# A change to a kernel

A Trainium2 kernel in Tile for eight cores. Each change is traced through the code before it is run; then its result is given, and at the end why.

## The inputs

From the reference program:

~~~python
kernel_name = 'mk_rec_standalone_d1_rec_r8_e3acd2'
_drawn_inputs = setup_float32
def setup_float32(seed: int=0):
    np.random.seed(seed)
    _w = jnp.asarray
    def _rec_inputs():
        import jax
        import jax.numpy as jnp
        _rk = jax.random.key(0)
        r_x0 = -0.000292821 + 1.00034 * jax.random.normal(jax.random.fold_in(_rk, 1), (512, 32, 64), jnp.float32)
        return r_x0
    r_x0 = _rec_inputs()
    def _L0_rec_setup():
        import jax, jax.numpy as jnp
        import numpy as np
        BATCH, FIELD, EMB = (256, 32, 64)
        LAYER_SIZES = [64, 64, 64]
        OUT_DIM = 1
        FINAL_DIM = sum(LAYER_SIZES)
        def _cin_layer(W, b, xk, x0):
            return jnp.einsum('ohm,bhd,bmd->bod', W, xk, x0) + b[None, :, None]
        key = jax.random.key(0)
        ks = jax.random.split(key, 10)
        inp = {'x0': jax.random.normal(ks[0], (BATCH, FIELD, EMB), dtype=jnp.float32), 'W1': jax.random.normal(ks[1], (LAYER_SIZES[0], FIELD, FIELD), dtype=jnp.float32) * 0.05, 'b1': jax.random.normal(ks[2], (LAYER_SIZES[0],), dtype=jnp.float32) * 0.05, 'W2': jax.random.normal(ks[3], (LAYER_SIZES[1], LAYER_SIZES[0], FIELD), dtype=jnp.float32) * 0.05, 'b2': jax.random.normal(ks[4], (LAYER_SIZES[1],), dtype=jnp.float32) * 0.05, 'W3': jax.random.normal(ks[5], (LAYER_SIZES[2], LAYER_SIZES[1], FIELD), dtype=jnp.float32) * 0.05, 'b3': jax.random.normal(ks[6], (LAYER_SIZES[2],), dtype=jnp.float32) * 0.05, 'W_out': jax.random.normal(ks[7], (FINAL_DIM, OUT_DIM), dtype=jnp.float32) * 0.05, 'b_out': jax.random.normal(ks[8], (OUT_DIM,), dtype=jnp.float32) * 0.05}
        return inp
    _L0_rec_all = _L0_rec_setup()
    _L0_rec_in = {k: v for k, v in _L0_rec_all.items() if k in ('W1', 'b1', 'W2', 'b2', 'W3', 'b3', 'W_out', 'b_out')}
    del _L0_rec_all
    return {'r_x0': r_x0, 'L0_rec_W1': _L0_rec_in['W1'], 'L0_rec_b1': _L0_rec_in['b1'], 'L0_rec_W2': _L0_rec_in['W2'], 'L0_rec_b2': _L0_rec_in['b2'], 'L0_rec_W3': _L0_rec_in['W3'], 'L0_rec_b3': _L0_rec_in['b3'], 'L0_rec_W_out': _L0_rec_in['W_out'], 'L0_rec_b_out': _L0_rec_in['b_out']}
def setup_float32(seed=0):
    import zlib
    import numpy as np
    out = dict(_drawn_inputs(seed))
    spreads = {}
    factors = {'L0_rec_b2': 6.441}
    for name, (base, spread) in spreads.items():
        noise = np.random.default_rng([zlib.crc32(name.encode()), seed]).standard_normal(out[name].shape)
        drawn = base * np.exp(spread * noise) if base else spread * noise
        out[name] = jnp.asarray(drawn.astype(out[name].dtype))
    for name, factor in factors.items():
        out[name] = (out[name] * factor).astype(out[name].dtype)
    return out
def setup_inputs():
    return {k: jnp.asarray(v).astype(jnp.bfloat16) for k, v in setup_float32(0).items()}
~~~

## The kernel

This version passes the check below.

~~~python
from concourse import bass, mybir
BF = mybir.dt.bfloat16
F32 = mybir.dt.float32
ALU = mybir.AluOpType
ACTF = mybir.ActivationFunctionType
def input_shard_spec():
    return {"r_x0": (("core_a", "core_b", "hbm"), None, None)}
def kernel(tc, ins, outs):
    nc = tc.nc
    x = ins["r_x0"]
    W1, W2, W3 = ins["L0_rec_W1"], ins["L0_rec_W2"], ins["L0_rec_W3"]
    b1, b2, b3 = ins["L0_rec_b1"], ins["L0_rec_b2"], ins["L0_rec_b3"]
    wo, bo = ins["L0_rec_W_out"], ins["L0_rec_b_out"]
    out = outs[0]
    PE, DVE, ACT, POOL = nc.tensor, nc.vector, nc.scalar, nc.gpsimd
    with (
        tc.sbuf_pool(name="sb", bufs=1) as sb,
        tc.psum_pool(name="pe", bufs=2) as pe,
        tc.psum_pool(name="pm", bufs=4) as pm,
        tc.tile_pool(name="dr", bufs=1, space=bass.MemoryType.DRAM) as dr,
    ):
        X = sb.tile([128, 1024], BF, name="X")
        xv = x[:, :, :].rearrange("(b q) h d -> (q h) b d", q=4)
        Xd = [dr.tile([128, 512], BF, name=f"Xd{c}") for c in range(2)]
        W3s = sb.tile([64, 2048], BF, name="W3s")
        W1s = sb.tile([64, 1024], BF, name="W1s")
        W2x = sb.tile([64, 4096], BF, name="W2x")
        wcol = sb.tile([64, 3], BF, name="wcol")
        bcol = sb.tile([64, 3], BF, name="bcol")
        b2d = sb.tile([128, 1], BF, name="b2d")
        w1d = sb.tile([128, 1], BF, name="w1d")
        boc = sb.tile([64, 1], BF, name="boc")
        XB = sb.tile([128, 4, 1024], BF, name="XB")
        XA = [sb.tile([128, 4, 1024], BF, name=f"XA{t}") for t in range(2)]
        F = [sb.tile([128, 4, 1024], BF, name=f"F{t}") for t in range(4)]
        XX = sb.tile([128, 1024], BF, name="XX")
        cols = [slice(512 * c, 512 * c + 512) for c in range(2)]
        def view(t, rows, off, dims):
            a = t[rows]
            return bass.AP(a.tensor, a.offset + off, [a.ap[0]] + dims)
        I32 = sb.tile([128, 32], BF, name="I32")
        I24 = sb.tile([128, 2, 24], BF, name="I24")
        I2 = sb.tile([128, 64], BF, name="I2")
        I2h = sb.tile([128, 64], BF, name="I2h")
        S64 = sb.tile([128, 64], BF, name="S64")
        I4 = mybir.dt.int32
        D1 = sb.tile([128, 64], I4, name="D1")
        E1 = sb.tile([128, 32], I4, name="E1")
        E2 = sb.tile([128, 64], I4, name="E2")
        E3 = sb.tile([128, 1], I4, name="E3")
        D2 = sb.tile([128, 64], F32, name="D2")
        ge = sb.tile([128, 64], F32, name="ge")
        one1 = sb.tile([128, 1], F32, name="one1")
        mkh = sb.tile([128, 2], BF, name="mkh")
        mk1 = sb.tile([128, 1], F32, name="mk1")
        B2 = sb.tile([128, 2], BF, name="B2")
        BD = sb.tile([128, 2], F32, name="BD")
        mask4 = sb.tile([128, 4], BF, name="mask4")
        c64 = sb.tile([64, 32], F32, name="c64")
        L = sb.tile([128, 256], BF, name="L")
        RA = sb.tile([128, 2, 128], BF, name="RA")
        def load_x(c, eng):
            eng.dma_start(
                out=X[:, cols[c]].rearrange("p (b d) -> p b d", d=64), in_=xv[:, 8 * c : 8 * c + 8, :],
            )
        def load_xb(q, c, eng):
            eng.dma_start(
                out=XB[:, q, cols[c]],
                in_=Xd[c][32 * q + 16 : 32 * q + 32, :].unsqueeze(0).to_broadcast([8, 16, 512]),
            )
        def load_xa(t, q, c, eng):
            eng.dma_start(
                out=XA[t][:, q, cols[c]],
                in_=X[32 * q + 8 * t : 32 * q + 8 * t + 8, cols[c]].unsqueeze(1).to_broadcast([8, 16, 512]),
            )
        SP, AQ = nc.sync, nc.scalar
        order = tc.manual_schedule()
        order.__enter__()
        I32v = I32[:].rearrange("p (f i) -> p f i", f=2)
        ALL = slice(0, 128)
        o64 = slice(0, 64)
        w1v = W1s[:].rearrange("o (i j) -> o i j", j=32)
        w1t = W1s[:].rearrange("o (i j) -> o j i", j=32)
        mine = sb.tile([2, 32], BF, name="mine")
        every = sb.tile([2, 8, 32], BF, name="every")
        warm = sb.tile([128, 512], BF, name="warm")
        LT = sb.tile([128, 2, 128], BF, name="LT")
        AH = sb.tile([128, 4, 64], BF, name="AH")
        AR = sb.tile([128, 4, 64], BF, name="AR")
        GH = sb.tile([64, 512], BF, name="GH")
        GDH = sb.tile([64, 128], BF, name="GDH")
        SH = sb.tile([64, 2, 16, 24], BF, name="SH")
        DH = sb.tile([128, 64], BF, name="DH")
        V3m = sb.tile([128, 32], BF, name="V3m")
        V3s = sb.tile([64, 34], BF, name="V3s")
        V3v = V3s[:].rearrange("o (h k) -> o h k", h=2)
        SW = sb.tile([128, 16, 17], BF, name="SW")
        SWf = SW[:].rearrange("p i j -> p (i j)")
        GO = sb.tile([128, 256], BF, name="GO")
        GOv = GO[:].rearrange("p (a b) -> p a b", a=16)
        GR = sb.tile([128, 2, 4, 16], BF, name="GR")
        SS = sb.tile([128, 16, 24], BF, name="SS")
        GDU = sb.tile([128, 2, 4, 2, 16], BF, name="GDU")
        gduv = GDU[:].rearrange("p z r f c -> p z (r f c)")
        DU = sb.tile([128, 2, 64], BF, name="DU")
        C4 = sb.tile([128, 4], BF, name="C4")
        CB = sb.tile([64, 2], F32, name="CB")
        t1 = sb.tile([64, 1], F32, name="t1")
        t2 = sb.tile([64, 1], F32, name="t2")
        t3 = sb.tile([64, 1], F32, name="t3")
        Hs = [sb.tile([128, 2, 512], BF, name=f"Hs{c}") for c in range(2)]
        P = [sb.tile([128, 2, 512], BF, name=f"P{c}") for c in range(2)]
        load_x(0, SP)
        AQ.dma_start(out=W1s[:], in_=W1[:, :, :].rearrange("o a b -> o (a b)"))
        SP.dma_start(out=Xd[0][:].rearrange("p (b d) -> p b d", d=64), in_=xv[:, 0:8, :])
        AQ.dma_start(out=W3s[:], in_=W3[:, :, :].rearrange("o a b -> o (a b)"))
        SP.dma_start(out=W2x[:, 0:2048], in_=W2[:, :, :].rearrange("o a b -> o (a b)"))
        load_x(1, AQ)
        DVE.memset(warm[:], 0.0)
        for t, step in ((D1, -1), (D2, -2)):
            POOL.iota(
                t[:], pattern=[[step, 64]], base=128, channel_multiplier=1, allow_small_or_imprecise_dtypes=True
            )
        POOL.dma_start(out=wcol[:], in_=wo[:, :].rearrange("(t o) u -> o (t u)", o=64))
        POOL.dma_start(out=bcol[:, 0:1], in_=b1[:].unsqueeze(1))
        cc_cm = tc.collective(replica_groups=[list(range(8))], shared_outs=[every[:]], sems=1)
        cc = cc_cm.__enter__()
        (recv,) = cc.sems
        w_ps = pm.tile([128, 512], F32, name="w_ps", tag="m")
        def fill(n):
            for _ in range(n):
                PE.matmul(w_ps[:], lhsT=warm[:, 0:128], rhs=warm[:], start=True, stop=True)
        fill(5)
        DVE.tensor_scalar(out=E1[:], in0=D1[:, 0:32], scalar1=31, scalar2=None, op0=ALU.bitwise_and)
        DVE.tensor_scalar(out=I32[:], in0=E1[:], scalar1=0.0, scalar2=None, op0=ALU.is_equal)
        DVE.tensor_copy(I24[:, :, 0:16], I32v)
        DVE.tensor_copy(I24[:, :, 16:24], I32v[:, :, 0:8])
        for t in range(2):
            DVE.tensor_tensor(
                out=L[:, 128 * t : 128 * t + 128].rearrange("p (f s i) -> p f s i", f=2, s=4),
                in0=I32v.unsqueeze(2).to_broadcast([128, 2, 4, 16]),
                in1=view(I24, ALL, 4 * t + 1, [[24, 2], [1, 4], [1, 16]]), op=ALU.add,
            )
        DVE.memset(L[:, 248:256], 0.0)
        DVE.tensor_scalar(out=one1[:], in0=D1[:, 0:1], scalar1=248.0, scalar2=None, op0=ALU.is_ge)
        lt_ps = pm.tile([128, 2, 128], F32, name="lt_ps", tag="m")
        for t in range(2):
            PE.matmul(
                lt_ps[:, t, :], lhsT=L[0:32, 128 * t : 128 * t + 128],
                rhs=I32[0:32, :].unsqueeze(1).to_broadcast([32, 4, 32]), start=True, stop=True,
            )
        ACT.mul(LT[:], lt_ps[:], -1.0)
        fill(1)
        DVE.tensor_scalar(out=E2[:], in0=D1[:], scalar1=63, scalar2=None, op0=ALU.bitwise_and)
        DVE.tensor_scalar(out=E3[:], in0=D1[:, 0:1], scalar1=1, scalar2=None, op0=ALU.bitwise_and)
        DVE.tensor_scalar(out=I2[:], in0=E2[:], scalar1=0.0, scalar2=None, op0=ALU.is_equal)
        DVE.tensor_scalar(out=I2h[:], in0=I2[:], scalar1=0.5, scalar2=None, op0=ALU.mult)
        DVE.tensor_copy(
            RA[:].rearrange("p t (a b) -> p (t a) b", b=16), I32[:, 0:16].unsqueeze(2).to_broadcast([128, 16, 16])
        )
        for kh in range(2):
            DVE.tensor_scalar(
                out=mkh[:, kh : kh + 1], in0=E3[:], scalar1=float(kh), scalar2=None, op0=ALU.is_equal
            )
        DVE.tensor_scalar(out=ge[:], in0=D2[:], scalar1=128.0, scalar2=None, op0=ALU.is_ge)
        DVE.scalar_tensor_tensor(out=S64[:], in0=D2[:], scalar=129.0, in1=ge[:], op0=ALU.is_le, op1=ALU.mult)
        def square(c, t, q):
            e = pe.tile([128, 512], F32, name="ea", tag="ea")
            PE.matmul(
                e[:], lhsT=L[32 * q : 32 * q + 32, 128 * (t - 2) : 128 * (t - 2) + 128],
                rhs=X[32 * q : 32 * q + 32, cols[c]], start=True, stop=True,
            )
            if t == 2:
                ACT.activation(F[t][:, q, cols[c]], e[:], ACTF.Square)
            else:
                ACT.activation(F[t][0:121, q, cols[c]], e[0:121, :], ACTF.Square, bias=one1[0:121, :])
        def spread(c, q):
            e = pe.tile([128, 512], F32, name="ed", tag="ed")
            PE.matmul(
                e[:], lhsT=RA[32 * q : 32 * q + 32, 1, :], rhs=X[32 * q : 32 * q + 32, cols[c]],
                start=True, stop=True,
            )
            DVE.tensor_tensor(out=F[1][:, q, cols[c]], in0=e[:], in1=XB[:, q, cols[c]], op=ALU.mult)
        def product(c, t, q):
            DVE.tensor_tensor(
                out=F[t][:, q, cols[c]], in0=XA[t][:, q, cols[c]], in1=XB[:, q, cols[c]], op=ALU.mult
            )
        def xx(c):
            POOL.tensor_tensor(out=XX[:, cols[c]], in0=X[:, cols[c]], in1=X[:, cols[c]], op=ALU.mult)
        accs = {}
        def form_tile(key, c, A, t, first=False, last=False):
            kk = 121 if t == 3 else 128
            if first:
                accs[key] = [pm.tile([128, 512], F32, name="acc", tag="m") for _ in range(2)]
            for q in range(4):
                PE.matmul(
                    accs[key][q // 2][64 * (q % 2) : 64 * (q % 2) + 64, :],
                    lhsT=A[0:kk, t, :], rhs=F[t][0:kk, q, cols[c]], start=first, stop=last,
                )
        def form_small(key, c, wt, src, last=False):
            for q in range(4):
                PE.matmul(
                    accs[key][q // 2][64 * (q % 2) : 64 * (q % 2) + 64, :],
                    lhsT=wt[32 * q : 32 * q + 32, :], rhs=src[32 * q : 32 * q + 32, cols[c]],
                    start=False, stop=last,
                )
        def h_out(c):
            for j in range(2):
                ACT.copy(Hs[c][:, j, :], accs["h", c][j][:])
        def r_out(c):
            for j in range(2):
                DVE.tensor_tensor(out=P[c][:, j, :], in0=accs["r", c][j][:], in1=Hs[c][:, j, :], op=ALU.mult)
        for q in range(4):
            load_xa(0, q, 0, POOL)
        for q in range(4):
            load_xb(q, 0, SP)
        xx(0)
        POOL.dma_start(out=Xd[1][:], in_=X[:, cols[1]])
        for q in range(4):
            load_xa(0, q, 1, SP)
        POOL.dma_start(out=w1d[64:128, :], in_=wo[0:64, :])
        for q in range(4):
            load_xa(1, q, 1, POOL)
        for q in range(4):
            load_xb(q, 1, SP)
        POOL.memset(GDU[:], 0.0)
        POOL.dma_start(out=b2d[:], in_=b2[:].unsqueeze(1).unsqueeze(2).to_broadcast([64, 2, 1]))
        xx(1)
        def sym_off(eng):
            eng.tensor_tensor(
                out=GH[:, 0:256].rearrange("o (a b) -> o a b", a=16),
                in0=w1v[:, 0:16, 16:32], in1=w1t[:, 0:16, 16:32], op=ALU.add,
            )
        sym_off(DVE)
        for j0, n in ((0, 16), (16, 8)):
            DVE.tensor_tensor(
                out=SH[:, :, :, j0 : j0 + n],
                in0=view(W1s, o64, 0, [[16 * 33, 2], [32, 16], [1, n]]),
                in1=view(W1s, o64, 0, [[16 * 33, 2], [1, 16], [32, n]]), op=ALU.add,
            )
        square(0, 2, 0)
        square(0, 2, 1)
        fill(1)
        for f in range(2):
            DVE.tensor_copy(
                GH[:, 256:512].rearrange("o (t f s i) -> o f t s i", t=2, f=2, s=4)[:, f],
                view(SH, o64, 384 * f + 1, [[4, 2], [1, 4], [25, 16]]),
            )
        for f in range(2):
            DVE.memset(GH[:, 384 + 64 * f + 56 : 384 + 64 * f + 64], 0.0)
        DVE.tensor_scalar(out=GH[:, 504:505], in0=bcol[:, 0:1], scalar1=2.0, scalar2=None, op0=ALU.mult)
        DVE.tensor_copy(
            GDH[:].rearrange("o (r i) -> o r i", r=4),
            W1s[:, 0:1024:33].unsqueeze(1).to_broadcast([64, 4, 32]),
        )
        square(0, 2, 2)
        square(0, 2, 3)
        fill(1)
        v3_ps = pm.tile([128, 16], F32, name="v3_ps", tag="m")
        for k0 in range(16):
            PE.matmul(
                v3_ps[:, k0 : k0 + 1], lhsT=W3s[:, k0 : k0 + 127 * 16 + 1 : 16], rhs=wcol[:, 2:3],
                start=True, stop=True,
            )
        DVE.tensor_copy(V3v[:, :, 16:17], wcol[:, 1:2].unsqueeze(1).to_broadcast([64, 2, 1]))
        DVE.tensor_tensor(
            out=V3m[:].rearrange("p (h k) -> p h k", h=2),
            in0=v3_ps[:].unsqueeze(1).to_broadcast([128, 2, 16]),
            in1=mkh[:].unsqueeze(2).to_broadcast([128, 2, 16]), op=ALU.mult,
        )
        square(0, 3, 0)
        square(0, 3, 1)
        fill(2)
        ah_ps = pm.tile([128, 4, 64], F32, name="ah_ps", tag="m")
        for t in range(4):
            PE.matmul(
                ah_ps[:, t, :], lhsT=GH[:, 128 * t : 128 * t + 128],
                rhs=(I2 if t < 2 else I2h)[0:64, :], start=True, stop=True,
            )
        ACT.copy(AH[:], ah_ps[:])
        v3t_ps = pm.tile([64, 32], F32, name="v3t_ps", tag="m")
        PE.matmul(v3t_ps[:], lhsT=S64[:], rhs=V3m[:], start=True, stop=True)
        DVE.tensor_copy(V3v[:, :, 0:16], v3t_ps[:].rearrange("o (h k) -> o h k", h=2))
        DVE.tensor_copy(
            W2x[:, 2048:4096].rearrange("o (h m) -> o h m", m=32)[:, :, 0:16],
            W2x[:, 0:2048].rearrange("o (h m) -> o h m", m=32)[:, :, 16:32],
        )
        square(0, 3, 2)
        square(0, 3, 3)
        fill(2)
        dh_ps = pm.tile([128, 64], F32, name="dh_ps", tag="m")
        PE.matmul(dh_ps[:], lhsT=GDH[:], rhs=I2[0:64, :], start=True, stop=False)
        for t in range(2):
            PE.matmul(dh_ps[:], lhsT=LT[:, t, :], rhs=AH[:, 2 + t, :], start=False, stop=(t == 1))
        product(0, 0, 0)
        DVE.tensor_copy(DH[:], dh_ps[:])
        product(0, 0, 1)
        def fold_mm(j):
            q_ps = pm.tile([128, 8, 34], F32, name=f"q_ps{j}", tag="m")
            for i in range(8):
                m = 8 * j + i
                PE.matmul(q_ps[:, i, :], lhsT=W2x[:, m : m + 127 * 32 + 1 : 32], rhs=V3s[:], start=True, stop=True)
            return q_ps
        def fold_sw(j, q_ps):
            ms = slice(8 * j, 8 * j + 8)
            DVE.tensor_copy(SW[0:64, ms, :], q_ps[0:64, :, 0:17])
            DVE.tensor_copy(SW[64:128, ms, :], q_ps[64:128, :, 17:34])
        def fold_go(j, q_ps):
            ms = slice(8 * j, 8 * j + 8)
            ACT.copy(GOv[0:64, ms, :], q_ps[0:64, :, 17:33])
            ACT.copy(GOv[64:128, :, ms].rearrange("p a b -> p b a"), q_ps[64:128, :, 0:16])
        q0 = fold_mm(0)
        square(1, 2, 0)
        square(1, 2, 1)
        q1 = fold_mm(1)
        fold_go(0, q0)
        fold_sw(0, q0)
        fold_sw(1, q1)
        fold_go(1, q1)
        product(0, 0, 2)
        product(0, 0, 3)
        form_tile(("h", 0), 0, AH, 2, first=True)
        spread(0, 0)
        spread(0, 1)
        form_tile(("h", 0), 0, AH, 3)
        square(1, 2, 2)
        square(1, 2, 3)
        form_small(("h", 0), 0, DH[:], XX)
        spread(0, 2)
        spread(0, 3)
        form_tile(("h", 0), 0, AH, 0)
        square(1, 3, 0)
        square(1, 3, 1)
        for j0, n in ((0, 16), (16, 8)):
            DVE.tensor_tensor(
                out=SS[:, :, j0 : j0 + n], in0=SW[:, :, 0:n],
                in1=SW[:, 0:n, 0:16].rearrange("p i j -> p j i"), op=ALU.add,
            )
        DVE.tensor_copy(GR[:], view(SS, ALL, 1, [[4, 2], [1, 4], [25, 16]]))
        DVE.memset(GR[:, 1, 3, 8:16], 0.0)
        DVE.tensor_scalar(out=GR[64:128, 1, 3, 8:9], in0=w1d[64:128, :], scalar1=2.0, scalar2=None, op0=ALU.mult)
        form_tile(("h", 0), 0, AH, 1, last=True)
        h_out(0)
        square(1, 3, 2)
        square(1, 3, 3)
        for f in range(2):
            ps = slice(64 * f, 64 * f + 64)
            POOL.tensor_copy(GDU[ps, 0, :, f, :], SWf[ps, 0:272:18].unsqueeze(1).to_broadcast([64, 4, 16]))
            POOL.tensor_copy(GDU[ps, 1, :, f, :], SWf[ps, 16:272:17].unsqueeze(1).to_broadcast([64, 4, 16]))
        POOL.dma_start(out=bcol[:, 1:2], in_=b2[:].unsqueeze(1))
        POOL.dma_start(out=bcol[:, 2:3], in_=b3[:].unsqueeze(1))
        POOL.dma_start(out=boc[:], in_=bo[:].unsqueeze(1).to_broadcast([64, 1]))
        ar_ps = pm.tile([128, 2, 64], F32, name="ar_ps", tag="m")
        for t in range(2):
            PE.matmul(ar_ps[:, t, :], lhsT=GO[:, 128 * t : 128 * t + 128], rhs=I2[:], start=True, stop=True)
        ACT.copy(AR[:, 0:2, :], ar_ps[:])
        ar2_ps = pm.tile([128, 2, 64], F32, name="ar2_ps", tag="m")
        for t in range(2):
            for f in range(2):
                ps = slice(64 * f, 64 * f + 64)
                PE.matmul(
                    ar2_ps[ps, t, :], lhsT=GR[ps, t, :, :].rearrange("p s i -> p (s i)"), rhs=I2h[ps, :],
                    start=True, stop=True,
                )
        ACT.copy(AR[:, 2:4, :], ar2_ps[:])
        for q in range(2):
            product(1, 0, q)
        form_tile(("h", 1), 1, AH, 2, first=True)
        du_ps = pe.tile([128, 2, 64], F32, name="du_ps", tag="ed")
        PE.matmul(du_ps[:, 1, :], lhsT=gduv[:, 1, :], rhs=I2[:], start=True, stop=True)
        PE.matmul(du_ps[:, 0, :], lhsT=gduv[:, 0, :], rhs=I2[:], start=True, stop=False)
        for t in range(2):
            PE.matmul(du_ps[:, 0, :], lhsT=LT[:, t, :], rhs=AR[:, 2 + t, :], start=False, stop=(t == 1))
        DVE.tensor_copy(DU[:], du_ps[:])
        form_tile(("h", 1), 1, AH, 3)
        form_small(("h", 1), 1, DH[:], XX)
        c_ps = pe.tile([128, 1], F32, name="c_ps", tag="ed")
        for r in range(4):
            PE.matmul(c_ps[32 * r : 32 * r + 32, :], lhsT=V3m[:], rhs=b2d[:], start=True, stop=True)
        for t in (B2, BD):
            POOL.memset(t[:], 0.0)
            POOL.memset(t[0:64, 0:1], 1.0)
            POOL.memset(t[64:128, 1:2], 1.0)
        POOL.memset(mask4[:], 0.0)
        for q in range(4):
            POOL.memset(mask4[32 * q : 32 * q + 32, q : q + 1], 1.0)
        POOL.memset(c64[:], 64.0)
        POOL.tensor_tensor(out=t1[:], in0=wcol[:, 1:2], in1=bcol[:, 1:2], op=ALU.mult)
        POOL.tensor_tensor(out=t2[:], in0=wcol[:, 2:3], in1=bcol[:, 2:3], op=ALU.mult)
        POOL.tensor_tensor(out=t3[:], in0=t1[:], in1=t2[:], op=ALU.add)
        for q in range(4):
            if q >= 2:
                product(1, 0, q)
        for q in range(4):
            product(1, 1, q)
        def r_forms(c):
            for t in (2, 3):
                form_tile(("r", c), c, AR, t, first=(t == 2))
            form_small(("r", c), c, DU[:, 0, :], XX)
            form_small(("r", c), c, DU[:, 1, :], X)
            form_tile(("r", c), c, AR, 0)
            form_tile(("r", c), c, AR, 1, last=True)
        r_forms(0)
        r_out(0)
        form_tile(("h", 1), 1, AH, 0)
        form_tile(("h", 1), 1, AH, 1, last=True)
        h_out(1)
        DVE.tensor_scalar(out=C4[:], in0=mask4[:], scalar1=c_ps[:], scalar2=None, op0=ALU.mult)
        DVE.scalar_tensor_tensor(
            out=CB[:], in0=boc[:].to_broadcast([64, 2]), scalar=1.0 / 4096.0,
            in1=t3[:].to_broadcast([64, 2]), op0=ALU.mult, op1=ALU.add,
        )
        r_forms(1)
        r_out(1)
        z = pe.tile([128, 8, 4], F32, name="z", tag="ed")
        for cj in range(8):
            PE.matmul(
                z[:, cj, :], lhsT=X[:, 128 * cj : 128 * cj + 128], rhs=C4[:],
                start=(cj == 0), stop=False, skip_group_check=True,
            )
        for c in range(2):
            for j in range(2):
                for k in range(4):
                    PE.matmul(
                        z[:, 4 * c + k, 2 * j : 2 * j + 2], lhsT=P[c][:, j, 128 * k : 128 * k + 128], rhs=B2[:],
                        start=False, stop=True, skip_group_check=True,
                    )
        Zs = sb.tile([128, 32], F32, name="Zs")
        DVE.tensor_copy(Zs[:], z[:].rearrange("p a b -> p (a b)"))
        y_ps = pe.tile([2, 32], F32, name="y_ps", tag="ea")
        PE.matmul(y_ps[:], lhsT=CB[:], rhs=c64[:], start=True, stop=False)
        PE.matmul(y_ps[:], lhsT=BD[:], rhs=Zs[:], start=False, stop=True)
        DVE.tensor_copy(mine[:], y_ps[:])
        cc.remote_dma_broadcast_einops(every[:], mine[:], remote_sem=recv, repeat="R p f -> S p R f")
        cc.wait_inc(recv, 16, acquire=[every[:]])
        cc_cm.__exit__(None, None, None)
        nc.sync.dma_start(
            out=out[:, :].rearrange("(r l q) u -> l r (q u)", l=2, q=4),
            in_=every[:].rearrange("l r (k q) -> l (r k) q", q=4),
        )
        order.__exit__(None, None, None)
~~~

## The check

Each version is built for the chip and then run in the instruction-level simulator with its race detector on. The run must end, and the outputs must be finite and agree with the reference within bounds. A version can fail by a data race, a semaphore race, a deadlock, NaN or inf, wrong values, a read of memory that it has not written, or a refusal by the build. The simulator fills memory that was never written with NaN and refuses most reads of bytes that still belong to an earlier tile. Tile gives a tile its slot at its first write; tiles of one tag take their slots in the order in which the code first writes them, while other ready work may be reordered; a deadlock over slots is found when the kernel is built.

## Change 1, to the kernel above

~~~diff
--- before.py
+++ after.py
@@ -28,7 +28,8 @@
         wcol = sb.tile([64, 3], BF, name="wcol")
         bcol = sb.tile([64, 3], BF, name="bcol")
         b2d = sb.tile([128, 1], BF, name="b2d")
-        w1d = sb.tile([128, 1], BF, name="w1d")
+        bw = sb.tile([128, 2], BF, name="bw")
+        bwf = sb.tile([128, 2], F32, name="bwf")
         boc = sb.tile([64, 1], BF, name="boc")
         XB = sb.tile([128, 4, 1024], BF, name="XB")
         XA = [sb.tile([128, 4, 1024], BF, name=f"XA{t}") for t in range(2)]
@@ -50,7 +51,6 @@
         E3 = sb.tile([128, 1], I4, name="E3")
         D2 = sb.tile([128, 64], F32, name="D2")
         ge = sb.tile([128, 64], F32, name="ge")
-        one1 = sb.tile([128, 1], F32, name="one1")
         mkh = sb.tile([128, 2], BF, name="mkh")
         mk1 = sb.tile([128, 1], F32, name="mk1")
         B2 = sb.tile([128, 2], BF, name="B2")
@@ -111,18 +111,24 @@
         Hs = [sb.tile([128, 2, 512], BF, name=f"Hs{c}") for c in range(2)]
         P = [sb.tile([128, 2, 512], BF, name=f"P{c}") for c in range(2)]
         load_x(0, SP)
-        AQ.dma_start(out=W1s[:], in_=W1[:, :, :].rearrange("o a b -> o (a b)"))
+        SP.dma_start(out=W1s[:], in_=W1[:, :, :].rearrange("o a b -> o (a b)"))
         SP.dma_start(out=Xd[0][:].rearrange("p (b d) -> p b d", d=64), in_=xv[:, 0:8, :])
-        AQ.dma_start(out=W3s[:], in_=W3[:, :, :].rearrange("o a b -> o (a b)"))
+        SP.dma_start(out=W3s[:], in_=W3[:, :, :].rearrange("o a b -> o (a b)"))
         SP.dma_start(out=W2x[:, 0:2048], in_=W2[:, :, :].rearrange("o a b -> o (a b)"))
-        load_x(1, AQ)
-        DVE.memset(warm[:], 0.0)
-        for t, step in ((D1, -1), (D2, -2)):
+        load_x(1, SP)
+        Lz = sb.tile([128, 4, 256], BF, name="Lz")
+        DVE.memset(Lz[:], 0.0)
+        def ramp(t, step):
             POOL.iota(
                 t[:], pattern=[[step, 64]], base=128, channel_multiplier=1, allow_small_or_imprecise_dtypes=True
             )
+        ramp(D1, -1)
+        POOL.memset(warm[:], 0.0)
+        ramp(D2, -2)
         POOL.dma_start(out=wcol[:], in_=wo[:, :].rearrange("(t o) u -> o (t u)", o=64))
-        POOL.dma_start(out=bcol[:, 0:1], in_=b1[:].unsqueeze(1))
+        POOL.dma_start(out=b2d[:], in_=b2[:].unsqueeze(1).unsqueeze(2).to_broadcast([64, 2, 1]))
+        for r in range(2):
+            POOL.dma_start(out=bw[64 * r : 64 * r + 64, 0:1], in_=b1[:].unsqueeze(1))
         cc_cm = tc.collective(replica_groups=[list(range(8))], shared_outs=[every[:]], sems=1)
         cc = cc_cm.__enter__()
         (recv,) = cc.sems
@@ -142,7 +148,8 @@
                 in1=view(I24, ALL, 4 * t + 1, [[24, 2], [1, 4], [1, 16]]), op=ALU.add,
             )
         DVE.memset(L[:, 248:256], 0.0)
-        DVE.tensor_scalar(out=one1[:], in0=D1[:, 0:1], scalar1=248.0, scalar2=None, op0=ALU.is_ge)
+        for q in range(4):
+            (DVE.tensor_copy if q < 2 else ACT.copy)(Lz[32 * q : 32 * q + 32, q, :], L[32 * q : 32 * q + 32, :])
         lt_ps = pm.tile([128, 2, 128], F32, name="lt_ps", tag="m")
         for t in range(2):
             PE.matmul(
@@ -150,7 +157,7 @@
                 rhs=I32[0:32, :].unsqueeze(1).to_broadcast([32, 4, 32]), start=True, stop=True,
             )
         ACT.mul(LT[:], lt_ps[:], -1.0)
-        fill(1)
+        fill(2)
         DVE.tensor_scalar(out=E2[:], in0=D1[:], scalar1=63, scalar2=None, op0=ALU.bitwise_and)
         DVE.tensor_scalar(out=E3[:], in0=D1[:, 0:1], scalar1=1, scalar2=None, op0=ALU.bitwise_and)
         DVE.tensor_scalar(out=I2[:], in0=E2[:], scalar1=0.0, scalar2=None, op0=ALU.is_equal)
@@ -162,18 +169,15 @@
             DVE.tensor_scalar(
                 out=mkh[:, kh : kh + 1], in0=E3[:], scalar1=float(kh), scalar2=None, op0=ALU.is_equal
             )
+        DVE.tensor_copy(bwf[:, 0:1], bw[:, 0:1])
         DVE.tensor_scalar(out=ge[:], in0=D2[:], scalar1=128.0, scalar2=None, op0=ALU.is_ge)
         DVE.scalar_tensor_tensor(out=S64[:], in0=D2[:], scalar=129.0, in1=ge[:], op0=ALU.is_le, op1=ALU.mult)
         def square(c, t, q):
             e = pe.tile([128, 512], F32, name="ea", tag="ea")
             PE.matmul(
-                e[:], lhsT=L[32 * q : 32 * q + 32, 128 * (t - 2) : 128 * (t - 2) + 128],
-                rhs=X[32 * q : 32 * q + 32, cols[c]], start=True, stop=True,
-            )
-            if t == 2:
-                ACT.activation(F[t][:, q, cols[c]], e[:], ACTF.Square)
-            else:
-                ACT.activation(F[t][0:121, q, cols[c]], e[0:121, :], ACTF.Square, bias=one1[0:121, :])
+                e[:], lhsT=Lz[:, q, 128 * (t - 2) : 128 * (t - 2) + 128], rhs=X[:, cols[c]], start=True, stop=True,
+            )
+            ACT.activation(F[t][:, q, cols[c]], e[:], ACTF.Square)
         def spread(c, q):
             e = pe.tile([128, 512], F32, name="ed", tag="ed")
             PE.matmul(
@@ -181,21 +185,20 @@
                 start=True, stop=True,
             )
             DVE.tensor_tensor(out=F[1][:, q, cols[c]], in0=e[:], in1=XB[:, q, cols[c]], op=ALU.mult)
-        def product(c, t, q):
-            DVE.tensor_tensor(
+        def product(c, t, q, eng=DVE):
+            eng.tensor_tensor(
                 out=F[t][:, q, cols[c]], in0=XA[t][:, q, cols[c]], in1=XB[:, q, cols[c]], op=ALU.mult
             )
         def xx(c):
             POOL.tensor_tensor(out=XX[:, cols[c]], in0=X[:, cols[c]], in1=X[:, cols[c]], op=ALU.mult)
         accs = {}
         def form_tile(key, c, A, t, first=False, last=False):
-            kk = 121 if t == 3 else 128
             if first:
                 accs[key] = [pm.tile([128, 512], F32, name="acc", tag="m") for _ in range(2)]
             for q in range(4):
                 PE.matmul(
                     accs[key][q // 2][64 * (q % 2) : 64 * (q % 2) + 64, :],
-                    lhsT=A[0:kk, t, :], rhs=F[t][0:kk, q, cols[c]], start=first, stop=last,
+                    lhsT=A[:, t, :], rhs=F[t][:, q, cols[c]], start=first, stop=last,
                 )
         def form_small(key, c, wt, src, last=False):
             for q in range(4):
@@ -206,10 +209,13 @@
                 )
         def h_out(c):
             for j in range(2):
-                ACT.copy(Hs[c][:, j, :], accs["h", c][j][:])
+                ACT.activation(Hs[c][:, j, :], accs["h", c][j][:], ACTF.Identity, bias=bwf[:, 0:1])
         def r_out(c):
             for j in range(2):
-                DVE.tensor_tensor(out=P[c][:, j, :], in0=accs["r", c][j][:], in1=Hs[c][:, j, :], op=ALU.mult)
+                DVE.scalar_tensor_tensor(
+                    out=P[c][:, j, :], in0=accs["r", c][j][:], scalar=bwf[:, 1:2], in1=Hs[c][:, j, :],
+                    op0=ALU.add, op1=ALU.mult,
+                )
         for q in range(4):
             load_xa(0, q, 0, POOL)
         for q in range(4):
@@ -218,29 +224,31 @@
         POOL.dma_start(out=Xd[1][:], in_=X[:, cols[1]])
         for q in range(4):
             load_xa(0, q, 1, SP)
-        POOL.dma_start(out=w1d[64:128, :], in_=wo[0:64, :])
         for q in range(4):
             load_xa(1, q, 1, POOL)
         for q in range(4):
             load_xb(q, 1, SP)
+        for r in range(2):
+            SP.dma_start(out=bw[64 * r : 64 * r + 64, 1:2], in_=wo[0:64, :])
+        SP.dma_start(out=bcol[:, 1:2], in_=b2[:].unsqueeze(1))
+        SP.dma_start(out=bcol[:, 2:3], in_=b3[:].unsqueeze(1))
+        SP.dma_start(out=boc[:], in_=bo[:].unsqueeze(1).to_broadcast([64, 1]))
         POOL.memset(GDU[:], 0.0)
-        POOL.dma_start(out=b2d[:], in_=b2[:].unsqueeze(1).unsqueeze(2).to_broadcast([64, 2, 1]))
         xx(1)
-        def sym_off(eng):
-            eng.tensor_tensor(
-                out=GH[:, 0:256].rearrange("o (a b) -> o a b", a=16),
-                in0=w1v[:, 0:16, 16:32], in1=w1t[:, 0:16, 16:32], op=ALU.add,
-            )
-        sym_off(DVE)
+        for f in range(2):
+            ps = slice(64 * f, 64 * f + 64)
+            POOL.tensor_copy(GDU[ps, 0, :, f, :], SWf[ps, 0:272:18].unsqueeze(1).to_broadcast([64, 4, 16]))
+            POOL.tensor_copy(GDU[ps, 1, :, f, :], SWf[ps, 16:272:17].unsqueeze(1).to_broadcast([64, 4, 16]))
+        DVE.tensor_tensor(
+            out=GH[:, 0:256].rearrange("o (a b) -> o a b", a=16),
+            in0=w1v[:, 0:16, 16:32], in1=w1t[:, 0:16, 16:32], op=ALU.add,
+        )
         for j0, n in ((0, 16), (16, 8)):
             DVE.tensor_tensor(
                 out=SH[:, :, :, j0 : j0 + n],
                 in0=view(W1s, o64, 0, [[16 * 33, 2], [32, 16], [1, n]]),
                 in1=view(W1s, o64, 0, [[16 * 33, 2], [1, 16], [32, n]]), op=ALU.add,
             )
-        square(0, 2, 0)
-        square(0, 2, 1)
-        fill(1)
         for f in range(2):
             DVE.tensor_copy(
                 GH[:, 256:512].rearrange("o (t f s i) -> o f t s i", t=2, f=2, s=4)[:, f],
@@ -248,53 +256,47 @@
             )
         for f in range(2):
             DVE.memset(GH[:, 384 + 64 * f + 56 : 384 + 64 * f + 64], 0.0)
-        DVE.tensor_scalar(out=GH[:, 504:505], in0=bcol[:, 0:1], scalar1=2.0, scalar2=None, op0=ALU.mult)
         DVE.tensor_copy(
             GDH[:].rearrange("o (r i) -> o r i", r=4),
             W1s[:, 0:1024:33].unsqueeze(1).to_broadcast([64, 4, 32]),
         )
-        square(0, 2, 2)
-        square(0, 2, 3)
-        fill(1)
+        DVE.tensor_copy(V3v[:, :, 16:17], wcol[:, 1:2].unsqueeze(1).to_broadcast([64, 2, 1]))
+        for q in range(4):
+            square(0, 2, q)
         v3_ps = pm.tile([128, 16], F32, name="v3_ps", tag="m")
         for k0 in range(16):
+            if k0 == 8:
+                square(0, 3, 0)
             PE.matmul(
                 v3_ps[:, k0 : k0 + 1], lhsT=W3s[:, k0 : k0 + 127 * 16 + 1 : 16], rhs=wcol[:, 2:3],
                 start=True, stop=True,
             )
-        DVE.tensor_copy(V3v[:, :, 16:17], wcol[:, 1:2].unsqueeze(1).to_broadcast([64, 2, 1]))
         DVE.tensor_tensor(
             out=V3m[:].rearrange("p (h k) -> p h k", h=2),
             in0=v3_ps[:].unsqueeze(1).to_broadcast([128, 2, 16]),
             in1=mkh[:].unsqueeze(2).to_broadcast([128, 2, 16]), op=ALU.mult,
         )
-        square(0, 3, 0)
-        square(0, 3, 1)
-        fill(2)
+        DVE.tensor_copy(
+            W2x[:, 2048:4096].rearrange("o (h m) -> o h m", m=32)[:, :, 0:16],
+            W2x[:, 0:2048].rearrange("o (h m) -> o h m", m=32)[:, :, 16:32],
+        )
         ah_ps = pm.tile([128, 4, 64], F32, name="ah_ps", tag="m")
         for t in range(4):
             PE.matmul(
                 ah_ps[:, t, :], lhsT=GH[:, 128 * t : 128 * t + 128],
                 rhs=(I2 if t < 2 else I2h)[0:64, :], start=True, stop=True,
             )
+        square(0, 3, 1)
         ACT.copy(AH[:], ah_ps[:])
         v3t_ps = pm.tile([64, 32], F32, name="v3t_ps", tag="m")
         PE.matmul(v3t_ps[:], lhsT=S64[:], rhs=V3m[:], start=True, stop=True)
         DVE.tensor_copy(V3v[:, :, 0:16], v3t_ps[:].rearrange("o (h k) -> o h k", h=2))
-        DVE.tensor_copy(
-            W2x[:, 2048:4096].rearrange("o (h m) -> o h m", m=32)[:, :, 0:16],
-            W2x[:, 0:2048].rearrange("o (h m) -> o h m", m=32)[:, :, 16:32],
-        )
         square(0, 3, 2)
-        square(0, 3, 3)
-        fill(2)
         dh_ps = pm.tile([128, 64], F32, name="dh_ps", tag="m")
         PE.matmul(dh_ps[:], lhsT=GDH[:], rhs=I2[0:64, :], start=True, stop=False)
         for t in range(2):
             PE.matmul(dh_ps[:], lhsT=LT[:, t, :], rhs=AH[:, 2 + t, :], start=False, stop=(t == 1))
-        product(0, 0, 0)
-        DVE.tensor_copy(DH[:], dh_ps[:])
-        product(0, 0, 1)
+        square(0, 3, 3)
         def fold_mm(j):
             q_ps = pm.tile([128, 8, 34], F32, name=f"q_ps{j}", tag="m")
             for i in range(8):
@@ -311,50 +313,34 @@
             ACT.copy(GOv[64:128, :, ms].rearrange("p a b -> p b a"), q_ps[64:128, :, 0:16])
         q0 = fold_mm(0)
         square(1, 2, 0)
+        q1 = fold_mm(1)
         square(1, 2, 1)
-        q1 = fold_mm(1)
+        DVE.tensor_copy(DH[:], dh_ps[:])
+        fold_sw(0, q0)
+        product(0, 0, 0)
+        fold_sw(1, q1)
         fold_go(0, q0)
-        fold_sw(0, q0)
-        fold_sw(1, q1)
-        fold_go(1, q1)
-        product(0, 0, 2)
-        product(0, 0, 3)
         form_tile(("h", 0), 0, AH, 2, first=True)
-        spread(0, 0)
-        spread(0, 1)
-        form_tile(("h", 0), 0, AH, 3)
-        square(1, 2, 2)
-        square(1, 2, 3)
-        form_small(("h", 0), 0, DH[:], XX)
-        spread(0, 2)
-        spread(0, 3)
-        form_tile(("h", 0), 0, AH, 0)
-        square(1, 3, 0)
-        square(1, 3, 1)
+        product(0, 0, 1)
         for j0, n in ((0, 16), (16, 8)):
             DVE.tensor_tensor(
                 out=SS[:, :, j0 : j0 + n], in0=SW[:, :, 0:n],
                 in1=SW[:, 0:n, 0:16].rearrange("p i j -> p j i"), op=ALU.add,
             )
+        square(1, 2, 2)
+        fold_go(1, q1)
+        form_tile(("h", 0), 0, AH, 3)
         DVE.tensor_copy(GR[:], view(SS, ALL, 1, [[4, 2], [1, 4], [25, 16]]))
         DVE.memset(GR[:, 1, 3, 8:16], 0.0)
-        DVE.tensor_scalar(out=GR[64:128, 1, 3, 8:9], in0=w1d[64:128, :], scalar1=2.0, scalar2=None, op0=ALU.mult)
-        form_tile(("h", 0), 0, AH, 1, last=True)
-        h_out(0)
-        square(1, 3, 2)
-        square(1, 3, 3)
-        for f in range(2):
-            ps = slice(64 * f, 64 * f + 64)
-            POOL.tensor_copy(GDU[ps, 0, :, f, :], SWf[ps, 0:272:18].unsqueeze(1).to_broadcast([64, 4, 16]))
-            POOL.tensor_copy(GDU[ps, 1, :, f, :], SWf[ps, 16:272:17].unsqueeze(1).to_broadcast([64, 4, 16]))
-        POOL.dma_start(out=bcol[:, 1:2], in_=b2[:].unsqueeze(1))
-        POOL.dma_start(out=bcol[:, 2:3], in_=b3[:].unsqueeze(1))
-        POOL.dma_start(out=boc[:], in_=bo[:].unsqueeze(1).to_broadcast([64, 1]))
-        ar_ps = pm.tile([128, 2, 64], F32, name="ar_ps", tag="m")
+        product(0, 0, 2)
+        product(0, 0, 3)
+        square(1, 2, 3)
+        form_small(("h", 0), 0, DH[:], XX)
+        square(1, 3, 0)
+        ar_ps = pe.tile([128, 2, 64], F32, name="ar_ps", tag="ed")
         for t in range(2):
             PE.matmul(ar_ps[:, t, :], lhsT=GO[:, 128 * t : 128 * t + 128], rhs=I2[:], start=True, stop=True)
-        ACT.copy(AR[:, 0:2, :], ar_ps[:])
-        ar2_ps = pm.tile([128, 2, 64], F32, name="ar2_ps", tag="m")
+        ar2_ps = pe.tile([128, 2, 64], F32, name="ar2_ps", tag="ed")
         for t in range(2):
             for f in range(2):
                 ps = slice(64 * f, 64 * f + 64)
@@ -362,18 +348,32 @@
                     ar2_ps[ps, t, :], lhsT=GR[ps, t, :, :].rearrange("p s i -> p (s i)"), rhs=I2h[ps, :],
                     start=True, stop=True,
                 )
+        ACT.copy(AR[:, 0:2, :], ar_ps[:])
         ACT.copy(AR[:, 2:4, :], ar2_ps[:])
-        for q in range(2):
-            product(1, 0, q)
-        form_tile(("h", 1), 1, AH, 2, first=True)
+        spread(0, 0)
+        spread(0, 1)
+        form_tile(("h", 0), 0, AH, 0)
+        square(1, 3, 1)
+        spread(0, 2)
+        spread(0, 3)
+        square(1, 3, 2)
+        form_tile(("h", 0), 0, AH, 1, last=True)
+        h_out(0)
+        square(1, 3, 3)
+        for t in (2, 3):
+            form_tile(("r", 0), 0, AR, t, first=(t == 2))
         du_ps = pe.tile([128, 2, 64], F32, name="du_ps", tag="ed")
         PE.matmul(du_ps[:, 1, :], lhsT=gduv[:, 1, :], rhs=I2[:], start=True, stop=True)
         PE.matmul(du_ps[:, 0, :], lhsT=gduv[:, 0, :], rhs=I2[:], start=True, stop=False)
         for t in range(2):
             PE.matmul(du_ps[:, 0, :], lhsT=LT[:, t, :], rhs=AR[:, 2 + t, :], start=False, stop=(t == 1))
         DVE.tensor_copy(DU[:], du_ps[:])
-        form_tile(("h", 1), 1, AH, 3)
-        form_small(("h", 1), 1, DH[:], XX)
+        for t in (0, 1):
+            form_tile(("r", 0), 0, AR, t)
+        form_small(("r", 0), 0, DU[:, 1, :], X)
+        form_small(("r", 0), 0, DU[:, 0, :], XX, last=True)
+        for q in range(4):
+            product(1, 0, q)
         c_ps = pe.tile([128, 1], F32, name="c_ps", tag="ed")
         for r in range(4):
             PE.matmul(c_ps[32 * r : 32 * r + 32, :], lhsT=V3m[:], rhs=b2d[:], start=True, stop=True)
@@ -385,32 +385,32 @@
         for q in range(4):
             POOL.memset(mask4[32 * q : 32 * q + 32, q : q + 1], 1.0)
         POOL.memset(c64[:], 64.0)
+        product(1, 1, 1, POOL)
+        product(1, 1, 3, POOL)
         POOL.tensor_tensor(out=t1[:], in0=wcol[:, 1:2], in1=bcol[:, 1:2], op=ALU.mult)
         POOL.tensor_tensor(out=t2[:], in0=wcol[:, 2:3], in1=bcol[:, 2:3], op=ALU.mult)
         POOL.tensor_tensor(out=t3[:], in0=t1[:], in1=t2[:], op=ALU.add)
-        for q in range(4):
-            if q >= 2:
-                product(1, 0, q)
-        for q in range(4):
-            product(1, 1, q)
-        def r_forms(c):
-            for t in (2, 3):
-                form_tile(("r", c), c, AR, t, first=(t == 2))
-            form_small(("r", c), c, DU[:, 0, :], XX)
-            form_small(("r", c), c, DU[:, 1, :], X)
-            form_tile(("r", c), c, AR, 0)
-            form_tile(("r", c), c, AR, 1, last=True)
-        r_forms(0)
+        form_tile(("h", 1), 1, AH, 2, first=True)
+        form_tile(("h", 1), 1, AH, 3)
+        form_small(("h", 1), 1, DH[:], XX)
+        product(1, 1, 0)
+        product(1, 1, 2)
+        DVE.tensor_copy(bwf[:, 1:2], bw[:, 1:2])
         r_out(0)
         form_tile(("h", 1), 1, AH, 0)
         form_tile(("h", 1), 1, AH, 1, last=True)
         h_out(1)
+        for t in (2, 3):
+            form_tile(("r", 1), 1, AR, t, first=(t == 2))
+        form_small(("r", 1), 1, DU[:, 1, :], X)
+        form_small(("r", 1), 1, DU[:, 0, :], XX)
+        for t in (0, 1):
+            form_tile(("r", 1), 1, AR, t, last=(t == 1))
         DVE.tensor_scalar(out=C4[:], in0=mask4[:], scalar1=c_ps[:], scalar2=None, op0=ALU.mult)
         DVE.scalar_tensor_tensor(
             out=CB[:], in0=boc[:].to_broadcast([64, 2]), scalar=1.0 / 4096.0,
             in1=t3[:].to_broadcast([64, 2]), op0=ALU.mult, op1=ALU.add,
         )
-        r_forms(1)
         r_out(1)
         z = pe.tile([128, 8, 4], F32, name="z", tag="ed")
         for cj in range(8):
~~~

### Trace

1. The hunks, in order.
- Tiles: `w1d` and `one1` go; `bw` [128,2] BF, `bwf` [128,2] F32 and `Lz` [128,4,256] BF arrive.
- Loads: the W1, W3 and X loads move from AQ to SP. `warm` is zeroed by POOL. `b2d` loads early, and two POOL DMAs fill `bw[:, 0:1]`.
- Four copies put L blocks into `Lz`; the second fill becomes `fill(2)`; `bwf[:, 0:1]` is cast on DVE.
- `square` contracts over 128 rows with `Lz`. `form_tile` always uses 128 rows. `h_out` adds `bwf[:, 0:1]`, `r_out` adds `bwf[:, 1:2]`.
- SP loads `bw[:, 1:2]`, `bcol` and `boc`.
- The four POOL copies `SWf` -> `GDU` move up, directly behind `xx(1)`.
- `GH[:, 504:505]` and the write to `GR[64:128, 1, 3, 8:9]` go.
- The middle is reordered: squares, folds, products, spreads. `ar_ps` and `ar2_ps` move from tag "m" to "ed". The r forms of c=0 now precede the h forms of c=1, and two products move to POOL.

2. New bias path. Before, row 120 of F[3] was Square(0+1)=1, and column 504 of GH (128*3+120) held 2*b1, halved by `I2h`. That contributed b1 to every h output. Now `GH[:, 384 + 64 * f + 56 : 384 + 64 * f + 64]` zeroes 440:448 and 504:512, and `h_out` adds b1 per partition. The accumulator holds o on partitions 0-63 and again on 64-127, and `bw[64 * r : 64 * r + 64, 0:1]` loads b1 for r=0 and 1. `bwf` is written in full in column 0 before `h_out`. The r side does the same with `wo[0:64]` through `DVE.tensor_copy(bwf[:, 1:2], bw[:, 1:2])`, placed ahead of `r_out(0)`. Values agree, so this closes.

3. `Lz` squares. `DVE.memset(Lz[:], 0.0)` covers all of it; block q then receives L rows 32q..32q+31 at the same partitions. With q=2, rows 64-95 of X meet the nonzero rows and the other rows meet zeros, so the product equals the 32-row product. X is finite over all 128 partitions, loaded by `load_x`. F[3] is now written on all 128 rows (rows 120-127 are 0 from `L[:, 248:256]`), and A rows there are zero as well. Reading 128 rows in `form_tile` is backed by writes.

4. Slots of tag "m", four of them: w_ps 0, lt_ps 1, v3_ps 2, ah_ps 3, v3t_ps 0, dh_ps 1, q0 2, q1 3, h0 pair 0 and 1, r0 pair 2 and 3, h1 pair 0 and 1, r1 pair 2 and 3. Could one wait for a reader issued behind it? The last fill precedes v3t_ps. DH is copied before the first form of h0. Both `fold_go` and both `fold_sw` calls precede r0. `h_out(0)` precedes h1, and `r_out(0)` precedes r1. None closes a cycle.

5. Slots of tag "ed", two: ar_ps 0, ar2_ps 1, spreads 0,1,0,1, du_ps 0, c_ps 1, z 0. The AR copies stand before the first spread; each spread is evacuated on DVE; DU is copied before z. c_ps keeps slot 1 until C4, and y_ps uses "ea". No cycle here either.

6. Legality: POOL `product` reads XA and XB and writes F, all SBUF, so the Trainium skill's rule that GpSimd cannot touch PSUM is not met. `h_out` on ScalarE and `r_out` on VectorE each read one PSUM tensor plus SBUF; the Vector rule of at most one PSUM tensor input holds. `du_ps[:, 0, :]` starting after `du_ps[:, 1, :]` clears written bits but not data, and column block 1 gets no later add. Legal.

7. The moved GDU copies. The lines are now
`POOL.memset(GDU[:], 0.0)`, `xx(1)`, then `POOL.tensor_copy(GDU[ps, 0, :, f, :], SWf[ps, 0:272:18]...)`.
Who writes `SW` before this? `SWf` is only a view of `SW = sb.tile([128, 16, 17], BF, name="SW")`. The only writers are in `fold_sw`: `DVE.tensor_copy(SW[0:64, ms, :], ...)` and `DVE.tensor_copy(SW[64:128, ms, :], ...)`. `fold_sw(0, q0)` and `fold_sw(1, q1)` come later in the code, after both `fold_mm` calls. No memset of SW exists.

8. Could the read still be taken as following the write? Tile derives dependencies from the access history in the order the code issues instructions. At the POOL copy that history holds no write of SW, so the copy gets no wait on DVE; instead `fold_sw` becomes a write that must follow the read. The `manual_schedule` block is entered well before these lines, and nothing in the text adds an edge from `fold_sw` to the copy. Deferring the copy until after its own later writer would contradict the recorded order.

9. First trip, f=0: `ps` = 0:64, indices 0, 18, ..., 270 of 272: 16 diagonal elements, in bounds, none written. The second copy takes 16, 33, ..., 271, also unwritten. The f=1 trips repeat this on 64:128. SW also has no slot yet, since a slot comes at the first write. The read is therefore of never-written memory.

10. If it were let through, NaN would go into GDU, through `lhsT=gduv[:, 1, :]` into DU, and through `form_small` into every r accumulator. The read itself comes first, on every schedule.

11. Other moved reads: `bcol[:, 1:2]` and `boc` are loaded by SP before t1, t2 and CB. `SS` reads SW after both folds. `GO` is filled by both `fold_go` before ar_ps. These close.

12. The forecast rests on steps 7 to 9: four POOL reads of SW precede its first write in code order, with certainty. NaN would only be the consequence. No race is the first fault, since the later write is ordered behind the read. The version should fail as a read of unwritten memory.

Verdict before the run: it reads memory that it has not written, or goes out of bounds (chance of passing: 3 in 100).

### Result

The version read memory that it had not written, or went out of bounds.

~~~text
concourse.bass_interp.WorkerFailure: Worker process crashed during simulation: 1 (exit code 1), 2 (exit code 1), 3 (exit code 1), 4 (exit code 1), 5 (exit code 1), 6 (exit code 1), 7 (exit code 1), 8 (exit code 1)
Worker 1 raised RuntimeError: Attempt to read data for sbuf tensor SW_158 (id: 54) accessed memory that's uninitialized
(The other workers' errors are in this exception's `raised`, and on stderr.)
~~~

## Trying a fix

Steps 7 to 9 found it: the uninitialized sbuf tensor SW_158 in the message is `SW`, read by the `POOL.tensor_copy` lines behind `xx(1)`. A repair must place those copies behind `fold_sw(1, q1)`, the last writer, and ahead of the `du_ps` matmuls.

~~~diff
--- before.py
+++ after.py
@@ -236,8 +236,4 @@
         POOL.memset(GDU[:], 0.0)
         xx(1)
-        for f in range(2):
-            ps = slice(64 * f, 64 * f + 64)
-            POOL.tensor_copy(GDU[ps, 0, :, f, :], SWf[ps, 0:272:18].unsqueeze(1).to_broadcast([64, 4, 16]))
-            POOL.tensor_copy(GDU[ps, 1, :, f, :], SWf[ps, 16:272:17].unsqueeze(1).to_broadcast([64, 4, 16]))
         DVE.tensor_tensor(
             out=GH[:, 0:256].rearrange("o (a b) -> o a b", a=16),
@@ -320,4 +316,8 @@
         product(0, 0, 0)
         fold_sw(1, q1)
+        for f in range(2):
+            ps = slice(64 * f, 64 * f + 64)
+            POOL.tensor_copy(GDU[ps, 0, :, f, :], SWf[ps, 0:272:18].unsqueeze(1).to_broadcast([64, 4, 16]))
+            POOL.tensor_copy(GDU[ps, 1, :, f, :], SWf[ps, 16:272:17].unsqueeze(1).to_broadcast([64, 4, 16]))
         fold_go(0, q0)
         form_tile(("h", 0), 0, AH, 2, first=True)
~~~

Both folds together write all 128 partitions and all 16 by 17 elements of `SW` before the four copies, so Tile can order the reads behind them. No other Pool instruction stands between the old and new places, so the Pool order is unchanged and no new cycle arises. The `du_ps` matmuls still follow. The remaining risk is a second fault hidden by the crash, in the new bias path or the reordered slots; the recount finds none. Chance of passing: 88 in 100.

The patched version passed the check.

The patched version passed, so the four copies now read a written `SW`, and the other edits of the change met the check as well. The patch cures the fault: the order it adds is the one that the data needs, and the Pool order stays as it was. It gives up only the early place in the text. By the code, the same lines could also stand just ahead of the `du_ps` matmuls; that place was not run. The patched version was not run on a chip.

## Why change 1 failed

The rule that decides the case is the check's statement that a version fails by a read of memory that it has not written. Tile orders a read only behind writes already recorded. The original kernel called `fold_sw` for both halves before the same copies, which protected them.

A chip's result would be wrong (not run): leftover SBUF bytes would enter `GDU`, then `DU` and the r accumulators, since nothing makes Pool wait for the folds, and the fold writes wait for Pool's reads.

The trace in hindsight. The forecast was right. Steps 7 and 8 decided it, and they hold. Step 1 is too wide where it says that the X loads move from AQ to SP: only `load_x(1, AQ)` does, since `load_x(0, SP)` was on SP already. The failing run did not judge the values of the bias and `Lz` steps, since it stopped at the read. The patched version keeps those lines and passed, which bears out steps 2 to 6 and step 11 as far as the check reaches.

To carry over. When a read is moved earlier, find the writers of its source under the base name as well as the view, and check that every byte it reads has the write it needs ahead of the new position in code, since Tile orders a read only after writes already recorded.
